# A change to a kernel

A Trainium2 kernel in raw Bass. Each change is traced through the code before it is run; then its result is given, and at the end why.

## The inputs

The reference program's inputs, by name, type and shape:

~~~text
x: float32 [2, 1024, 256]
cond_1024: float32 [2, 256]
L0_cond_weight: float32 [1, 256, 256, 1]
L0_ffn_weight: float32 [256, 256]
L0_ffn_aux_weight1: float32 [256, 256]
L0_ffn_aux_weight2: float32 [256, 256]
L0_ffn_bias: float32 [256]
L1_cond_Wq1: float32 [256, 256]
L1_cond_bq1: float32 [256]
L1_cond_Wq2: float32 [256, 256]
L1_cond_bq2: float32 [256]
L1_cond_Wk1: float32 [256, 256]
L1_cond_bk1: float32 [256]
L1_cond_Wk2: float32 [256, 256]
L1_cond_bk2: float32 [256]
L1_cond_Wv: float32 [512, 256]
L1_cond_bv: float32 [256]
L1_cond_alpha: float32 []
L1_ffn_clip_x: float32 [1]
L1_ffn_clip_down: float32 [1]
L1_ffn_w_gate: float32 [704, 256]
L1_ffn_w_up: float32 [704, 256]
L1_ffn_w_down: float32 [256, 704]
~~~

## The kernel

This version passes the check below. Parts that the changes do not touch are left out, as marked.

~~~python
import math
from contextlib import ExitStack
import concourse.bass as bass
from concourse import mybir
P = 128
B, L, D, I = 2, 1024, 256, 704
DC = D // P
NQ = L // D
TOK = B * L
NT = TOK // P
TPB = L // P
# ... lines 12 to 17 stand in the diff
QMAX = 127.0
MAGIC = 1.5 * 2.0 ** 23
MIX_SCALE = 1.0 / math.sqrt(D)
ATT_SCALE = 1.0 / math.sqrt(D)
# ... lines 22 to 24 left out
I8 = mybir.dt.int8
ALU = mybir.AluOpType
ACT = mybir.ActivationFunctionType
# ... lines 28 to 54 stand in the diff
    ROWS_FIRST = 4
    WARM0 = 30
    AHEAD = 1
    def units_upto(u, on_pool):
        return sum((v in POOL_UNITS) == on_pool for v in range(u + 1))
    def sums(u):
        return 3 if u == 0 else 2 * (u + 1)
    pieces = [(0, 0, "dve", "pool"), (0, 1, "act", "act"), (0, 2, "dve", "pool"), (0, 3, "dve", "pool"),
              (0, 4, "act", "act"), (0, IF, "dve", "dve"),
              (1, 0, "dve", "pool"), (1, 1, "act", "act"), (1, 2, "dve", "pool"), (1, 3, "dve", "pool"),
              (1, 4, "act", "pool"), (1, IF, "dve", "pool"),
              (2, 0, "dve", "pool"), (2, 1, "act", "act"), (2, 2, "dve", "pool"), (2, 3, "dve", "pool"),
# ... lines 67 to 72 stand in the diff
        return sum(q[3] == engine for q in pieces[:pieces.index(piece) + 1])
    with ExitStack() as ctx:
        def sb(name, shape, dt, scope=ctx):
            return scope.enter_context(nc.sbuf_tensor(name, shape, dt))
        def sem(name):
            return ctx.enter_context(nc.semaphore(name))
        ident = sb("ident", [P, P], F32)
        identb = sb("identb", [P, P], BF16)
        ones = sb("ones", [P, P], F32)
        rows = sb("rows", [16, P], F32)
# ... lines 83 to 87 left out
        VW = D + 2
# ... lines 89 to 94 left out
        downT = sb("downT", [P, IC, D], BF16)
        on_s = sb("on_s", [P, 2, D], F32)
        ybc = on_s
        tcol = sb("tcol", [P, NT], F32)
        amax = sb("amax", [P, NT], F32)
# ... lines 100 to 104 left out
        spread = sb("spread", [P, P], F32)
        x1T = sb("x1T", [P, NH, DC, HALF], F32)
        with ExitStack() as scope:
# ... lines 108 to 115 stand in the diff
        outT = sb("outT", [P, DC, TOK], F32)
        with ExitStack() as scope:
            wl = sb("wl", [P, DC, D], F32, scope)
            wmix = sb("wmix", [P, B, DC, D], F32, scope)
# ... lines 120 to 129 left out
        with ExitStack() as scope:
            wgn = sb("wgn", [P, IC, D], F32, scope)
            wun = sb("wun", [P, IC, D], F32, scope)
            wdn = sb("wdn", [P, DC, I], F32, scope)
# ... lines 134 to 136 left out
        sb("hold_weights", [P, 2 * IC * D + DC * I + IC * D // 2], F32)
        with ExitStack() as scope:
            xh = sb("xh", [P, B, DC, NQ * D], F32R, scope)
# ... lines 140 to 154 stand in the diff
            hq = sb("hq", [P, IF, TOK], BF16, scope)
            hqr = sb("hqr", [P, L], BF16, scope)
            xq = sb("xq", [P, DC, TOK], BF16, scope)
            xi = sb("xi", [P, DC, TOK], I8, scope)
            hi8 = sb("hi8", [P, IF, TOK], I8, scope)
            hir = sb("hir", [P, L], I8, scope)
# ... lines 161 to 173 stand in the diff
        for name, n in (("ss", 4), ("s2", 4), ("rt", 4), ("r0", 4), ("t0", 4), ("dn", 4), ("ucol", 2), ("wbcol", 2),
                        ("q1", 4), ("prod", 4), ("bb", 2), ("bb0", 1), ("za", 2), ("zn", 2), ("ea", 2), ("se", 2),
                        ("re", 2), ("nap", 2), ("coef", 2), ("xs", 8), ("xsum", 4), ("vx", 4), ("vc", 4),
                        ("rcol", 4), ("ew", 2), ("sg", 2), ("sg127", 2), ("mx", 2), ("m2", 2), ("nb", 2), ("ls", 4),
# ... lines 178 to 182 left out
        def col(name, i=0, n=1):
            a = cs[name][0] + i
            return small[:, a:a + n]
        def flat(t):
            return t.rearrange("p a b -> p (a b)")
        ld_rows, ld_scal, ld_y, ld_mix = sem("ld_rows"), sem("ld_scal"), sem("ld_y"), sem("ld_mix")
        ld_x = [[sem(f"ld_x{b}{c}") for c in range(DC)] for b in range(B)]
        ld_a1, ld_a2, ld_wf = sem("ld_a1"), sem("ld_a2"), sem("ld_wf")
        ld_qk, ld_v, ld_q1, ld_ffn = sem("ld_qk"), sem("ld_v"), sem("ld_q1"), sem("ld_ffn")
        zeroed, ident_ready, ones_ready = sem("zeroed"), sem("ident_ready"), sem("ones_ready")
# ... lines 193 to 203 left out
        za_ready, ea_ready = sem("za_ready"), sem("ea_ready")
        wv_ready = sem("wv_ready")
        ct_ps, cth_ready, ctl_ready = sem("ct_ps"), sem("cth_ready"), sem("ctl_ready")
        xT_ps, h_ps, tanh_ready = sem("xT_ps"), sem("h_ps"), sem("tanh_ready")
        x1T_ready, x1h_ready, x1l_ready = sem("x1T_ready"), sem("x1h_ready"), sem("x1l_ready")
        q0_ps = sem("q0_ps")
        qh_ready, ql_ready = sem("qh_ready"), sem("ql_ready")
# ... lines 211 to 218 stand in the diff
        pool_step, dve_step = sem("pool_step"), sem("dve_step")
        am_ready, amT_ps = sem("am_ready"), sem("amT_ps")
# ... lines 221 to 237 left out
        def half(n):
            return slice((n % 2) * HALF, (n % 2 + 1) * HALF)
# ... lines 240 to 245 stand in the diff
            return full[:, i, s] if i < IF else short[:, s]
        def x_piece(t, n, c):
            return t[:, c, n * HALF:(n + 1) * HALF]
# ... lines 249 to 284 left out
        def _(act):
# ... lines 286 to 289 left out
            def copy(dst, src, ready):
                act.activation(dst, src, ACT.Copy).then_inc(ready, 1)
# ... lines 292 to 338 left out
            act.wait_ge(za_ready, 3)
            for b in range(B):
                act.activation(col("ea", b), col("za", b), ACT.Exp, bias=col("zn", b)).then_inc(ea_ready, 1)
            act.wait_ge(ld_scal, 48)
            act.activation(col("ew", 0, 2), scal[:, 1:3], ACT.Exp, scale=-1.0).then_inc(sige_ready, 1)
            layer0_out(1)
            mixed_hi(3)
            act.wait_ge(wv_ready, 2)
# ... lines 347 to 388 stand in the diff
                    if kind == "down":
                        act.activation(downT[:, :, c * P:(c + 1) * P],
                                       src[:, 0:IC * P].rearrange("p (i n) -> p i n", i=IC),
                                       ACT.Copy).then_inc(misc_used, 1)
# ... lines 393 to 423 stand in the diff
            copy(x_piece(xq, 0, 1), x_piece(xi, 0, 1), xq_act)
            act.wait_ge(xi_dve, 2)
            copy(x_piece(xq, 1, 0), x_piece(xi, 1, 0), xq_act)
            act.wait_ge(scales_ready, 1)
            def silu(u, s=slice(0, L)):
                act.activation(sil[:, u % 4, s], flat(ps[:, 4 * (u % 2):4 * (u % 2) + 2, :])[:, s], ACT.Silu,
                               scale=gus[:, units[u][0]:units[u][0] + 1]).then_inc(sil_ready, 1)
            def up_copy(u):
# ... lines 432 to 435 left out
                act.activation(upc[:, m % 2, :], flat(ps[:, 4 * (u % 2) + 2:4 * (u % 2) + 4, :]), ACT.Copy,
                               scale=gus[:, up_row:up_row + 1]).then_inc(upc_ready, 1)
# ... lines 438 to 454 left out
            for q in pieces:
                if q[2] == "act":
                    act.activation(piece_of(hi8, hir, q), piece_of(hid, hidr, q), ACT.Copy,
                                   scale=col("ih")).then_inc(rounded["act"], 1)
# ... lines 459 to 465 left out
        def _(dve):
            steps = [0]
            def link(ins):
                steps[0] += 1
                ins.then_inc(dve_step, 1)
                dve.wait_ge(dve_step, steps[0])
# ... lines 472 to 477 stand in the diff
                dve.tensor_tensor(wmix[:, k // DC, k % DC, :], wl[:, k % DC, :], ybc[:, k // DC, :],
                                  ALU.mult).then_inc(v_ready, 1)
            for k in range(1, B * DC, 2):
                dve.wait_ge(v_ready, B * DC)
                w = wmix[:, k // DC, k % DC, :]
                dve.scalar_tensor_tensor(out=outT[:, 0, k * D:(k + 1) * D], in0=w, scalar=1.0, in1=w, op0=ALU.mult,
                                         op1=ALU.mult, accum_out=col("ss", k)).then_inc(ss_ready, 1)
            dve.wait_ge(ss_ready, B * DC)
            dve.tensor_scalar(col("s2", 0, 4), col("ss", 0, 4), MIX_SCALE * MIX_SCALE, 1e-8, ALU.mult,
                              ALU.add).then_inc(s2_ready, 1)
# ... lines 488 to 494 left out
            for k in range(B * DC):
                w = wmix[:, k // DC, k % DC, :]
                dve.tensor_scalar(w, w, col("dn", k), None, ALU.mult).then_inc(w_ready, 1)
# ... lines 498 to 528 left out
            dve.tensor_copy(col("ucol", 0, 4), ps[:, 7, 0:4]).then_inc(vec_ready, 1)
# ... lines 530 to 568 left out
            def rank_one_vectors():
# ... lines 570 to 572 left out
                for b in range(B):
                    into = [col(v, 0, 4).rearrange("p (c b) -> p c b", b=B)[:, :, b] for v in ("vx", "vc")]
                    dve.tensor_scalar(into[0], col("xsum", b * DC, DC), col("nap", b), None,
                                      ALU.mult).then_inc(vxc_ready, 1)
                    dve.tensor_scalar(into[1], cols[:, C_COND + b * DC:C_COND + (b + 1) * DC], col("coef", b), None,
# ... lines 578 to 585 stand in the diff
            for c in range(DC):
                query_lo(0, c, ps[:, c, :])
            layer0_add(3)
# ... lines 589 to 619 stand in the diff
                wn, at_col, n = ((wgn, 0, IC // 2), (wun, IC, IC // 2), (wdn, 2 * IC, DC // 2))[k]
                s = slice(at_col + part * n, at_col + (part + 1) * n)
                link(dve.tensor_reduce(wmax[:, s], wn[:, part * n:(part + 1) * n, :], X_AXIS, ALU.max,
# ... lines 623 to 672 stand in the diff
            dve.reciprocal(col("ix"), col("sx")).then_inc(ix_ready, 1)
            dve.wait_ge(ix_ready, 1)
            def x_round(n, c):
                dve.tensor_scalar(x_piece(xi, n, c), x_piece(outT, n, c), col("ix"), None,
                                  ALU.mult).then_inc(xi_dve, 1)
# ... lines 678 to 682 left out
            dve.tensor_scalar(gus[:], wsc[:, 0:12], col("sx"), None, ALU.mult).then_inc(scales_ready, 1)
# ... lines 684 to 746 left out
        def _(pool):
# ... lines 748 to 756 left out
            def x_lo(b, c, ready):
                pool.wait_ge(xh_ready, DC * b + c + 1)
                pool.tensor_tensor(xl[:, b, c, :], xn[:, b, c, :], xh[:, b, c, :].bitcast(F32),
                                   ALU.subtract).then_inc(ready, 1)
            for m, (at_row, v) in enumerate(vectors):
                if m == ROWS_FIRST:
                    x_lo(0, 0, xl1_ready)
                pool.dma_start(rows[at_row:at_row + v.shape[0], :], v).then_inc(ld_rows, 16)
            for n, s in enumerate((alpha, clip_x, clip_down)):
                pool.dma_start(scal[:, n:n + 1],
                               s.rearrange("(a b) -> a b", a=1).broadcast_to([P, 1])).then_inc(ld_scal, 16)
            steps = [0]
            def link(ins):
                steps[0] += 1
                ins.then_inc(pool_step, 1)
                pool.wait_ge(pool_step, steps[0])
            def x1_lo(n):
                for c in range(DC):
                    pool.wait_ge(x1h_ready, n * DC + c + 1)
                    pool.tensor_tensor(x1l[:, n // 2, c, half(n)], x1T[:, n, c, :],
                                       x1h[:, n // 2, c, half(n)].bitcast(F32), ALU.subtract).then_inc(x1l_ready, 1)
            for c in range(DC):
# ... lines 779 to 789 stand in the diff
                    link(pool.tensor_scalar(w, w, MAGIC + QMAX, MAGIC - QMAX - 1.0, ALU.min, ALU.max))
# ... lines 791 to 796 stand in the diff
                pool.tensor_copy(x_piece(xq, n, c), x_piece(xi, n, c)).then_inc(xq_pool, 1)
            for m, u in enumerate(POOL_UNITS):
                pool.wait_ge(sil_ready, u + 2)
                pool.wait_ge(upc_ready, m + 1)
                pool.tensor_tensor(hidden(u), upc[:, m % 2, :], sil[:, u % 4, :], ALU.mult).then_inc(hid_pool, 1)
# ... lines 802 to 808 left out
        def _(pe):
            def square_T(bank, w):
                for i in range(DC):
                    for o in range(DC):
                        last = pe.transpose(ps[:, bank, i * D + o * P:i * D + (o + 1) * P], w[:, o, i * P:(i + 1) * P],
# ... lines 814 to 824 left out
            def three_passes(dst, operands, before=None):
                passes = [p for ah, al, bh, bl in operands for p in ((ah, bh), (ah, bl), (al, bh))]
                for n, (a, b) in enumerate(passes):
                    if before:
                        before(n)
                    last = pe.matmul(dst, a, b, start=(n == 0), stop=(n == len(passes) - 1))
                return last
# ... lines 832 to 921 left out
            def query(g, c, bank):
                b = g // 2
                pe.wait_ge(x1l_ready, DC * (g + 1))
# ... lines 925 to 927 left out
            pe.wait_ge(ctl_ready, DC * NH)
            pe.wait_ge(gl_ready, 1)
            for c in range(DC):
                query(0, c, c).then_inc(q0_ps, 1)
            x_T(3)
            project(3)
            def value(v, bank):
                b, t = v // TPB, slice((v % TPB) * P, (v % TPB + 1) * P)
                if v % 4 == 0:
# ... lines 937 to 1001 stand in the diff
                dst = ps[:, own_bank.get((kind, c), MISC), :].bitcast(BF16)
                for i in range(IC):
                    if k < 2:
                        m = P if i < IF else IREST
                        last = pe.transpose(dst[:, i * P:i * P + m], w8[k][0:m, i * D + c * P:i * D + (c + 1) * P],
                                            identb[0:m, 0:m])
                    elif i < IF:
                        last = pe.transpose(dst[:, i * P:(i + 1) * P], w8[k][:, c * I + i * P:c * I + (i + 1) * P],
                                            identb[:])
                    else:
                        pe.transpose(dst[:, i * P:(i + 1) * P], w8[k][:, (c + 1) * I - P:(c + 1) * I], identb[:])
                        last = pe.transpose(dst[0:IREST, i * P:(i + 1) * P], w8[k][:, (c + 1) * I - IREST:(c + 1) * I],
# ... lines 1014 to 1041 stand in the diff
                    for k in range(DC):
                        for n, (w, v) in enumerate(((wvf[:, DC + k, :], "vx"), (wvf[:, k, :], "vc"))):
# ... lines 1044 to 1071 stand in the diff
                for side in range(1 if i < IF else 2):
                    lo, m = (0, P) if i < IF else (side * IREST, IREST)
                    t = t0 + side * L + a * HALF
                    h = t // HALF
# ... lines 1076 to 1081 left out
                    for c in range(DC):
                        last = pe.matmul(ps[lo:lo + m, 4 * k + 2 * g + a, :], (gateT, upT)[g][:, c, i * P:i * P + m],
                                         xq[:, c, t:t + HALF], start=(c == 0), stop=(c == DC - 1))
                return last.then_inc(up_ps if g else gate_ps, 1)
            def up_read(u):
# ... lines 1087 to 1093 stand in the diff
                for u in range(2):
                    for g in range(2):
                        if u == 1 and g == 0 and a == 0:
                            pe.wait_ge(misc_used, misc_reads(misc_order[-1]))
                        ffn_half(u, g, a)
            def gate(u):
# ... lines 1100 to 1159 left out
def kernel(**inputs):
# ... lines 1161 to 1165 left out
    for name in INPUTS:
# ... lines 1167 to 1170 left out
        args.append(nc.dram_tensor(f"in_{name}", a.shape, mybir.dt.from_np(a.dtype), kind="ExternalInput").ap())
    args.append(nc.dram_tensor("result", (B, L, D), F32, kind="ExternalOutput").ap())
# ... lines 1173 to 1175 left out
~~~

## The check

Each version is built for the chip and then run in the instruction-level simulator with its race detector on. The run must end, and the outputs must be finite and agree with the reference within bounds. A version can fail by a data race, a semaphore race, a deadlock, NaN or inf, wrong values, a read of memory that it has not written, or a refusal by the build. The simulator fills memory that was never written with NaN and refuses most reads of bytes that still belong to an earlier tile.

## Change 1, to the kernel above

~~~diff
--- before.py
+++ after.py
@@ -12,6 +12,9 @@
 HALF = 512
 NH = TOK // HALF
 NG = NH
+QP = 256
+NP = TOK // QP
+PPB = L // QP
 IF = I // P
 IREST = I - IF * P
 IC = IF + 1
@@ -28,27 +31,23 @@
 X_AXIS = mybir.AxisListType.X
 assert 2 * IREST == P and DC == 2 and B == 2
 def misc_schedule():
-    extra = {}
+    after_scores = {}
     for g in range(1, NG):
         for c in range(DC):
-            extra[4 * (g - 1) + 1 + c] = [("query", g, c)]
-    extra[1].insert(0, ("rank", 0))
-    for j, v in ((3, 12), (4, 13), (7, 14), (8, 15)):
-        extra[j] = [("value", v)]
-    extra[11], extra[12], extra[13] = [("gate", 0)], [("gate", 1)], [("up", 0)]
-    order = []
-    for j in range(NT):
-        if j >= 3:
-            order.append(("out", j - 3))
-        order += extra.get(j, [])
-    order += [("out", NT - 3), ("out", NT - 2), ("out", NT - 1), ("down", 0), ("down", 1), ("up", 1)]
-    return extra, order
+            after_scores[2 * (g - 1) + c] = ("query", g, c)
+    after_attend = {4: ("gate", 0), 5: ("gate", 1), 6: ("up", 0)}
+    order = [("rank", 0), after_scores[0], after_scores[1]]
+    for g in range(2, NP):
+        order.append(("out", g - 2))
+        order += [t[g] for t in (after_scores, after_attend) if g in t]
+    at_end = [("up", 1), ("out", NP - 2), ("down", 0), ("down", 1), ("tile", 0), ("tile", 1)]
+    return after_scores, after_attend, at_end, order + at_end
 def build_block(nc, x, cond, mix_w, l0_w, l0_a1, l0_a2, l0_bias, wq1, bq1, wq2, bq2, wk1, bk1, wk2, bk2,
                 wv, bv, alpha, clip_x, clip_down, w_gate, w_up, w_down, out):
-    extra, misc_order = misc_schedule()
+    after_scores, after_attend, at_end, misc_order = misc_schedule()
     misc_at = {item: n for n, item in enumerate(misc_order)}
     def misc_reads(item):
-        return sum(i[0] not in ("query", "value", "rank") for i in misc_order[:misc_at[item] + 1])
+        return sum(i[0] not in ("query", "rank") for i in misc_order[:misc_at[item] + 1])
     units = [(i, tp * L) for tp in range(B) for i in range(IF)] + [(IF, 0)]
     NU = len(units)
     POOL_UNITS = [1, 3, 5, 7, 9]
@@ -67,6 +66,10 @@
               (2, 4, "act", "pool"),
               (3, 0, "dve", "pool"), (3, 1, "act", "act"), (3, 2, "dve", "pool"), (3, 3, "dve", "pool"),
               (3, 4, "act", "act")]
+    def low_half_on(g, k):
+        return "dve" if k == 3 or (g == NP - 1 and k > 0) else "pool"
+    def low_halves(g, k, engine):
+        return sum(low_half_on(i, j) == engine for i in range(g + 1) for j in range(4) if (i, j) <= (g, k))
     def rounded_upto(piece, engine):
         return sum(q[2] == engine for q in pieces[:pieces.index(piece) + 1])
     def widened_upto(piece, engine):
@@ -108,8 +111,8 @@
             xn = sb("xn", [P, B, DC, NQ * D], F32, scope)
         with ExitStack() as scope:
             yst = sb("yst", [P, NH, DC, HALF], F32, scope)
-        prob = sb("prob", [P, 2, L], F32)
-        pth = sb("pth", [P, 2, TPB, P], F32R)
+        prob = sb("prob", [P, TPB, QP], F32)
+        pth0 = sb("pth0", [P, TPB, QP], F32R)
         with ExitStack() as scope:
             cth = sb("cth", [P, 2, DC, HALF], F32R, scope)
             ctl = sb("ctl", [P, 2, DC, HALF], F32R, scope)
@@ -140,15 +143,19 @@
             xl = sb("xl", [P, B, DC, NQ * D], F32R, scope)
             x1h = sb("x1h", [P, B, DC, L], F32R, scope)
             x1l = sb("x1l", [P, B, DC, L], F32R, scope)
-            vh = sb("vh", [P, NT, D], F32R, scope)
-            vl = sb("vl", [P, NT, D], F32R, scope)
+            vh = sb("vh", [P, NT, VW], F32R, scope)
+            vl = sb("vl", [P, NT, VW], F32R, scope)
             with ExitStack() as inner:
                 wTh = sb("wTh", [P, B, DC, D], F32R, inner)
                 wTl = sb("wTl", [P, B, DC, D], F32R, inner)
                 mh = sb("mh", [P, DC, D], F32R, inner)
                 ml = sb("ml", [P, DC, D], F32R, inner)
             with ExitStack() as inner:
-                ptl = sb("ptl", [P, 2, TPB, P], F32R, inner)
+                ptl = sb("ptl", [P, 2, TPB, QP], F32R, inner)
+        pth = [pth0, xh[:, 1].rearrange("p c n -> p (c n)").rearrange("p (k q) -> p k q", k=TPB)]
+        maxima = downT.rearrange("p i d -> p (i d)").bitcast(F32)
+        kmax = maxima[:, 0:2 * QP].rearrange("p (h q) -> p h q", h=2)
+        qmax = maxima[:, 2 * QP:3 * QP]
         with ExitStack() as scope:
             hid = sb("hid", [P, IF, TOK], F32, scope)
             hidr = sb("hidr", [P, L], F32, scope)
@@ -161,13 +168,10 @@
             sil = sb("sil", [P, 4, L], F32, scope)
             upc = sb("upc", [P, 2, L], F32, scope)
         ps = ctx.enter_context(nc.psum_tensor("ps", [P, 8, HALF], F32))
-        MISC = 7
-        own_bank = {("out", NT - 1): 6, ("down", 0): 4, ("down", 1): 5, ("up", 1): 7}
-        def attended(j):
-            return ps[:, 6, (j % 2) * D:(j % 2 + 1) * D] if j < NT - 1 else ps[:, 3, 0:D]
-        def probT_bank(j, a):
-            return a + (4 if j < NT - 1 else 0)
-        EARLY_V = 12
+        MISC, MAXB = 7, 6
+        own_bank = {("up", 1): 1, ("down", 0): 2, ("down", 1): 3, ("tile", 0): MAXB, ("tile", 1): 0}
+        def value_bank(v):
+            return (4, 5, 7)[v % 3]
         AMAX_BANK, HMAX_BANK = 1, 5
         cs = {}
         at = 0
@@ -211,8 +215,9 @@
         v_ps, vh_ready, vl_ready = sem("v_ps"), sem("vh_ready"), sem("vl_ready")
         vxc_ready, rcol_ready = sem("vxc_ready"), sem("rcol_ready")
         misc_ps, misc_used = sem("misc_ps"), sem("misc_used")
-        s_ps, nb_ready, p_ready = sem("s_ps"), sem("nb_ready"), sem("p_ready")
-        t_ps, pth_ready, ptl_ready = sem("t_ps"), sem("pth_ready"), sem("ptl_ready")
+        s_ps, kmax_ready, kmaxT_ps = sem("s_ps"), sem("kmax_ready"), sem("kmaxT_ps")
+        top_ready, top_ps, d_ready, p_ready = sem("top_ready"), sem("top_ps"), sem("d_ready"), sem("p_ready")
+        pth_ready, ptl_ready = sem("pth_ready"), {e: sem(f"ptl_ready_{e}") for e in ("dve", "pool")}
         o_ps, o_ready = sem("o_ps"), sem("o_ready")
         sige_ready = sem("sige_ready")
         winv_ready, w8_ready = sem("winv_ready"), sem("w8_ready")
@@ -240,6 +245,10 @@
         def hidden(u):
             i, t = units[u]
             return hid[:, i, t:t + L] if i < IF else hidr[:]
+        def queries(t, g, k):
+            return t[:, 0, k, (g // 2) % 2 * HALF + g % 2 * QP:(g // 2) % 2 * HALF + (g % 2 + 1) * QP]
+        def query_group(t, g, c):
+            return t[:, 0, c, half(g)]
         def piece_of(full, short, piece):
             n, i = piece[:2]
             s = slice(n * HALF, (n + 1) * HALF)
@@ -347,42 +356,40 @@
             for c in range(DC):
                 copy(wvh[:, c, 0:D], wvf[:, DC + c, :], wv_ready)
             def query_hi(g, c, src):
-                act.activation(xh[:, g // 2, c, half(g)], src, ACT.Identity, bias=col("ucol", c)).then_inc(qh_ready, 1)
+                act.activation(query_group(xh, g, c), src, ACT.Identity, bias=col("ucol", c)).then_inc(qh_ready, 1)
             layer0_out(2)
             for c in range(DC):
                 act.wait_ge(q0_ps, c + 1)
                 query_hi(0, c, ps[:, c, :])
             layer0_out(3)
             def value_hi(v, bank):
-                copy(vh[:, v, :], ps[:, bank, 0:D], vh_ready)
-            def softmax(j):
-                act.wait_ge(nb_ready, j + 1)
-                if j >= 2:
-                    act.wait_ge(t_ps, 2 * (j - 1))
-                if j >= 4:
-                    act.wait_ge(o_ready, j - 3)
-                act.activation(prob[:, j % 2, :], ps[:, 2 * (j % 2):2 * (j % 2) + 2, :], ACT.Exp,
-                               bias=col("nb", j % 2), scale=ATT_SCALE,
-                               accum_out=col("ls", j % 4)).then_inc(p_ready, 1)
-            def probT_hi(j):
-                for a in range(2):
-                    act.wait_ge(t_ps, 2 * j + a + 1)
-                    if j >= 2:
-                        act.wait_ge(o_ps, j - 1)
-                    copy(pth[:, j % 2, a * 4:(a + 1) * 4, :], ps[:, probT_bank(j, a), :], pth_ready)
-            def out_hi(j):
-                act.wait_ge(misc_ps, misc_at[("out", j)] + 1)
+                copy(vh[:, v, 0:D], ps[:, bank, 0:D], vh_ready)
+            def softmax(g):
+                for k in range(4):
+                    act.wait_ge(d_ready, 4 * g + k + 1)
+                    act.activation(prob[:, 2 * k:2 * k + 2, :], prob[:, 2 * k:2 * k + 2, :], ACT.Exp,
+                                   scale=ATT_SCALE).then_inc(p_ready, 1)
+                    if k == 0 and g >= 2:
+                        act.wait_ge(o_ps, 2 * (g - 1))
+                    act.wait_ge(p_ready, 4 * g + k + 1)
+                    copy(pth[g % 2][:, 2 * k:2 * k + 2, :], prob[:, 2 * k:2 * k + 2, :], pth_ready)
+            def out_hi(item):
+                act.wait_ge(misc_ps, misc_at[item] + 1)
                 act.wait_ge(rcol_ready, DC)
+                kind, n = item
+                g, tiles = (n, 2) if kind == "out" else (NP - 1, 1)
+                at_token = g * QP + (0 if kind == "out" else n * P)
+                src = ps[:, own_bank.get(item, MISC), 0:tiles * D].rearrange("p (t c q) -> p t c q", t=tiles, c=DC)
                 for c in range(DC):
-                    ins = act.activation(outT[:, c, j * P:(j + 1) * P], ps[:, own_bank.get(("out", j), MISC), c * P:(c + 1) * P], ACT.Identity,
-                                         bias=col("rcol", c * B + j // TPB))
+                    ins = act.activation(outT[:, c, at_token:at_token + tiles * P].rearrange("p (t q) -> p t q", t=tiles),
+                                         src[:, :, c, :], ACT.Identity, bias=col("rcol", c * B + g // PPB))
                 ins.then_inc(misc_used, 1)
             def extra_read(item):
                 act.wait_ge(misc_ps, misc_at[item] + 1)
                 if item[0] == "query":
                     query_hi(item[1], item[2], ps[:, MISC, :])
-                elif item[0] == "value":
-                    value_hi(item[1], MISC)
+                elif item[0] in ("out", "tile"):
+                    out_hi(item)
                 else:
                     src = ps[:, own_bank.get(item, MISC), :].bitcast(BF16)
                     kind, c = item
@@ -393,31 +400,23 @@
                     else:
                         act.activation((gateT if kind == "gate" else upT)[:, c, :], src[:, 0:I],
                                        ACT.Copy).then_inc(misc_used, 1)
-            for v in range(EARLY_V):
-                if v == 4:
-                    softmax(0)
+            for v in range(NT):
                 act.wait_ge(v_ps, v + 1)
-                value_hi(v, 4 + (v + 2) % 4)
+                value_hi(v, value_bank(v))
+            extra_read(after_scores[0])
+            softmax(0)
+            extra_read(after_scores[1])
             softmax(1)
-            for j in range(1, NT):
-                if j >= 2:
-                    probT_hi(j - 2)
-                if j >= 3:
-                    out_hi(j - 3)
-                if j >= 2:
-                    softmax(j)
-                for item in extra.get(j, []):
-                    if item[0] != "rank":
-                        extra_read(item)
-            probT_hi(NT - 2)
-            probT_hi(NT - 1)
-            out_hi(NT - 3)
+            for g in range(2, NP):
+                extra_read(("out", g - 2))
+                if g in after_scores:
+                    extra_read(after_scores[g])
+                softmax(g)
+                if g in after_attend:
+                    extra_read(after_attend[g])
             act.activation(col("junk"), ones[:, 0:1], ACT.Silu)
-            for item in misc_order[misc_at[("out", NT - 2)]:]:
-                if item[0] == "out":
-                    out_hi(item[1])
-                else:
-                    extra_read(item)
+            for item in at_end:
+                extra_read(item)
             act.wait_ge(ix_ready, 1)
             act.activation(x_piece(xi, 0, 1), x_piece(outT, 0, 1), ACT.Copy, scale=col("ix")).then_inc(xi_act, 1)
             act.wait_ge(xi_act, 1)
@@ -472,6 +471,10 @@
             def low(dst, src, hi, ready):
                 dve.tensor_tensor(dst, src, hi.bitcast(F32), ALU.subtract).then_inc(ready, 1)
             dve.memset(ones[:], 1.0).then_inc(ones_ready, 1)
+            dve.wait_ge(ones_ready, 1)
+            pairs = ones[:, 0:2 * NT].rearrange("p (v n) -> p v n", n=2)
+            dve.tensor_copy(vh[:, :, D:VW], pairs).then_inc(ones_ready, 1)
+            dve.tensor_scalar(vl[:, :, D:VW], pairs, 0.0, None, ALU.mult).then_inc(ones_ready, 1)
             dve.wait_ge(ld_y, 16)
             dve.wait_ge(ld_mix, 16)
             for k in range(B * DC):
@@ -578,8 +581,8 @@
                                       ALU.mult).then_inc(vxc_ready, 1)
             def query_lo(g, c, src):
                 dve.wait_ge(qh_ready, g * DC + c + 1)
-                dve.scalar_tensor_tensor(out=xl[:, g // 2, c, half(g)], in0=src, scalar=col("ucol", c),
-                                         in1=xh[:, g // 2, c, half(g)].bitcast(F32), op0=ALU.add,
+                dve.scalar_tensor_tensor(out=query_group(xl, g, c), in0=src, scalar=col("ucol", c),
+                                         in1=query_group(xh, g, c).bitcast(F32), op0=ALU.add,
                                          op1=ALU.subtract).then_inc(ql_ready, 1)
             layer0_add(2)
             broadcast_softmax()
@@ -589,31 +592,50 @@
             def value_lo(v, bank):
                 dve.wait_ge(vh_ready, v + 1)
                 dve.tensor_scalar(tcol[:, v:v + 1], ps[:, bank, D:D + 1], col("bb0"), None, ALU.add)
-                low(vl[:, v, :], ps[:, bank, 0:D], vh[:, v, :], vl_ready)
-            def row_max(j):
-                dve.wait_ge(s_ps, j + 1)
-                if j >= 2:
-                    dve.wait_ge(p_ready, j - 1)
-                link(dve.tensor_reduce(col("mx", j % 2), flat(ps[:, 2 * (j % 2):2 * (j % 2) + 2, :]), X_AXIS, ALU.max))
-                link(dve.tensor_tensor(col("m2", j % 2), col("mx", j % 2), tcol[:, j:j + 1], ALU.add))
-                dve.tensor_scalar(col("nb", j % 2), col("m2", j % 2), tcol[:, j:j + 1], -ATT_SCALE, ALU.subtract,
-                                  ALU.mult).then_inc(nb_ready, 1)
-            def probT_lo(j):
-                for a in range(2):
-                    dve.wait_ge(pth_ready, 2 * j + a + 1)
-                    low(flat(ptl[:, j % 2, a * 4:(a + 1) * 4, :]), ps[:, probT_bank(j, a), :],
-                        flat(pth[:, j % 2, a * 4:(a + 1) * 4, :]), ptl_ready)
-            def attention_out(j):
-                dve.wait_ge(p_ready, j + 1)
-                link(dve.reciprocal(col("rl", j % 2), col("ls", j % 4)))
-                dve.wait_ge(o_ps, j + 1)
-                if j >= 2:
-                    dve.wait_ge(misc_ps, misc_at[("out", j - 2)] + 1)
-                dve.tensor_scalar(on_s[:, j % 2, :], attended(j), col("rl", j % 2), None,
-                                  ALU.mult).then_inc(o_ready, 1)
-            def out_max(j):
-                dve.wait_ge(misc_used, misc_reads(("out", j)))
-                dve.tensor_reduce(amax[:, j:j + 1], outT[:, :, j * P:(j + 1) * P], mybir.AxisListType.XY, ALU.max,
+                low(vl[:, v, 0:D], ps[:, bank, 0:D], vh[:, v, 0:D], vl_ready)
+            def key_max(g, h):
+                dve.wait_ge(s_ps, 2 * g + h + 1)
+                ins = dve.tensor_reduce(kmax[:, h, :], flat(ps[:, 2 * h:2 * h + 2, :]).rearrange("p (k q) -> p q k", k=4),
+                                        X_AXIS, ALU.max)
+                if h:
+                    link(ins)
+                    dve.tensor_tensor(kmax[:, 0, :], kmax[:, 0, :], kmax[:, 1, :], ALU.max).then_inc(kmax_ready, 1)
+            def query_max(g):
+                t = tcol[:, 2 * g:2 * g + 2]
+                dve.wait_ge(kmaxT_ps, g + 1)
+                link(dve.tensor_reduce(col("mx", 0, 2), ps[:, MAXB, 0:QP].rearrange("p (t k) -> p t k", t=2), X_AXIS,
+                                       ALU.max))
+                link(dve.tensor_tensor(col("m2", 0, 2), col("mx", 0, 2), t, ALU.add))
+                dve.tensor_tensor(col("nb", 0, 2), col("m2", 0, 2), t, ALU.subtract).then_inc(top_ready, 1)
+            def distances(g):
+                dve.wait_ge(top_ps, g + 1)
+                link(dve.tensor_copy(qmax, ps[:, MAXB, QP:2 * QP]))
+                for k in range(4):
+                    if g >= 1:
+                        e = low_half_on(g - 1, k)
+                        dve.wait_ge(ptl_ready[e], low_halves(g - 1, k, e))
+                    dve.tensor_tensor(prob[:, 2 * k:2 * k + 2, :], ps[:, k, :].rearrange("p (k q) -> p k q", k=2),
+                                      qmax.unsqueeze(1).broadcast_to([P, 2, QP]), ALU.subtract).then_inc(d_ready, 1)
+            def prob_lo(g):
+                for k in range(4):
+                    if low_half_on(g, k) == "dve":
+                        dve.wait_ge(pth_ready, 4 * g + k + 1)
+                        low(ptl[:, g % 2, 2 * k:2 * k + 2, :], prob[:, 2 * k:2 * k + 2, :],
+                            pth[g % 2][:, 2 * k:2 * k + 2, :], ptl_ready["dve"])
+            def attention_out(g, tiles=(0, 1)):
+                dve.wait_ge(o_ps, 2 * g + tiles[-1] + 1)
+                for t in tiles:
+                    link(dve.reciprocal(col("rl", t), ps[:, 4 + t, D:D + 1]))
+                if g >= 1:
+                    dve.wait_ge(misc_ps, misc_at[("out", g - 1)] + 1)
+                for t in tiles:
+                    dve.tensor_scalar(on_s[:, t, :], ps[:, 4 + t, 0:D], col("rl", t), None,
+                                      ALU.mult).then_inc(o_ready, 1)
+            def out_max(item):
+                kind, n = item
+                at_token, width, to = (n * QP, QP, n) if kind == "out" else ((NP - 1) * QP + n * P, P, NP - 1 + n)
+                dve.wait_ge(misc_used, misc_reads(item))
+                dve.tensor_reduce(amax[:, to:to + 1], outT[:, :, at_token:at_token + width], mybir.AxisListType.XY, ALU.max,
                                   apply_absolute_value=True).then_inc(am_ready, 1)
             def ffn_weight_scales(k, part):
                 dve.wait_ge(ld_ffn, 16 * 7)
@@ -623,50 +645,57 @@
                                        apply_absolute_value=True))
                 link(dve.tensor_scalar(wsc[:, s], wmax[:, s], 1.0 / QMAX, None, ALU.mult))
                 dve.reciprocal(winv[:, s], wsc[:, s]).then_inc(winv_ready, 1)
-            for v in range(EARLY_V):
-                value_lo(v, 4 + (v + 2) % 4)
-                if v == 3:
-                    dve.wait_ge(vl_ready, 2)
-                    row_max(0)
+            def extra_lo(item):
+                dve.wait_ge(misc_ps, misc_at[item] + 1)
+                query_lo(item[1], item[2], ps[:, MISC, :])
+            for v in range(NT):
+                if v == 4:
+                    key_max(0, 0)
+                    key_max(0, 1)
+                value_lo(v, value_bank(v))
                 if v == 7:
                     rank_one_vectors()
+                if v == 9:
+                    dve.wait_ge(vl_ready, 2)
+                    query_max(0)
             dve.wait_ge(misc_ps, misc_at[("rank", 0)] + 1)
             for c in range(DC):
                 dve.scalar_tensor_tensor(out=col("rcol", c * B, B), in0=col("coef", 0, 2),
                                          scalar=cols[:, C_BV + c:C_BV + c + 1],
                                          in1=ps[:, MISC, 2 * c:2 * c + 2],
                                          op0=ALU.mult, op1=ALU.add).then_inc(rcol_ready, 1)
-            row_max(1)
-            for j in range(1, NT):
-                items = [i for i in extra.get(j, []) if i[0] in ("query", "value")]
-                def extra_lo(item):
-                    dve.wait_ge(misc_ps, misc_at[item] + 1)
-                    if item[0] == "query":
-                        query_lo(item[1], item[2], ps[:, MISC, :])
-                    else:
-                        value_lo(item[1], MISC)
-                if j in (2, EARLY_V):
-                    dve.wait_ge(vl_ready, EARLY_V if j == 2 else NT)
-                if j >= 2:
-                    probT_lo(j - 2)
-                    row_max(j)
-                if j >= 3:
-                    out_max(j - 3)
-                if j >= 2:
-                    attention_out(j - 2)
-                for item in items:
-                    extra_lo(item)
-                if 3 <= j < 9:
-                    ffn_weight_scales((j - 3) // 2, (j - 3) % 2)
-            probT_lo(NT - 2)
-            probT_lo(NT - 1)
-            out_max(NT - 3)
-            attention_out(NT - 2)
-            attention_out(NT - 1)
-            out_max(NT - 2)
-            out_max(NT - 1)
-            dve.wait_ge(am_ready, NT)
-            dve.tensor_reduce(col("am"), amax[:], X_AXIS, ALU.max).then_inc(am_ready, 1)
+            distances(0)
+            extra_lo(after_scores[0])
+            key_max(1, 0)
+            prob_lo(0)
+            dve.wait_ge(vl_ready, NT)
+            for g in range(1, NP):
+                if g >= 2:
+                    key_max(g, 0)
+                key_max(g, 1)
+                if g in after_scores:
+                    extra_lo(after_scores[g])
+                query_max(g)
+                distances(g)
+                if g < NP - 1:
+                    attention_out(g - 1)
+                    prob_lo(g)
+                    if g >= 2:
+                        out_max(("out", g - 2))
+                    if g <= 3:
+                        ffn_weight_scales(g - 1, 0)
+                        ffn_weight_scales(g - 1, 1)
+                else:
+                    prob_lo(g)
+                    attention_out(g - 1)
+                    out_max(("out", g - 2))
+            attention_out(NP - 1, (0,))
+            out_max(("out", NP - 2))
+            attention_out(NP - 1, (1,))
+            for t in range(2):
+                out_max(("tile", t))
+            dve.wait_ge(am_ready, NP + 1)
+            dve.tensor_reduce(col("am"), amax[:, 0:NP + 1], X_AXIS, ALU.max).then_inc(am_ready, 1)
             dve.wait_ge(amT_ps, 1)
             link(dve.tensor_scalar(spread[:], ps[:, AMAX_BANK, 0:P], col("sg127", 0), None, ALU.mult, ALU.max,
                                    accum_out=col("sx")))
@@ -779,11 +808,12 @@
                 x_lo(1, c, xl1_ready)
             for n in range(NH):
                 x1_lo(n)
-            for k, wn in enumerate((wgn, wun, wdn)):
+            def ffn_weight(k, rows):
+                wn = (wgn, wun, wdn)[k]
                 pool.wait_ge(winv_ready, 2 * (k + 1))
                 if k == 1:
                     pool.wait_ge(w8_ready, IC)
-                for i in range(IC if k < 2 else DC):
+                for i in rows:
                     j = k * IC + i
                     w = wn[:, i, :]
                     link(pool.tensor_scalar(w, w, winv[:, j:j + 1], MAGIC, ALU.mult, ALU.add))
@@ -791,6 +821,19 @@
                     width = D if k < 2 else I
                     pool.tensor_scalar(w8[k][:, i * width:(i + 1) * width], w, -MAGIC, 1.0, ALU.add,
                                        ALU.mult).then_inc(w8_ready, 1)
+            def prob_lo(g):
+                for k in range(4):
+                    if low_half_on(g, k) == "pool":
+                        pool.wait_ge(pth_ready, 4 * g + k + 1)
+                        pool.tensor_tensor(ptl[:, g % 2, 2 * k:2 * k + 2, :], prob[:, 2 * k:2 * k + 2, :],
+                                           pth[g % 2][:, 2 * k:2 * k + 2, :].bitcast(F32),
+                                           ALU.subtract).then_inc(ptl_ready["pool"], 1)
+            for g in range(NP):
+                prob_lo(g)
+                if 1 <= g < NP - 1:
+                    k, part = (g - 1) // 2, (g - 1) % 2
+                    n = (IC if k < 2 else DC) // 2
+                    ffn_weight(k, range(part * n, (part + 1) * n))
             pool.wait_ge(ix_ready, 1)
             for m, (n, c) in enumerate([(1, 1)] + [(n, c) for n in range(2, NH) for c in range(DC)]):
                 pool.wait_ge(xi_dve, m + 3)
@@ -937,65 +980,73 @@
                     pe.wait_ge(x1l_ready, DC * (v // 4 + 1))
                 return three_passes(ps[:, bank, 0:VW], [(x1h[:, b, k, t], x1l[:, b, k, t], wvh[:, k, :], wvl[:, k, :])
                                                         for k in range(DC)])
-            def scores(j):
-                b, t = j // TPB, slice((j % TPB) * P, (j % TPB + 1) * P)
-                pe.wait_ge(ql_ready, DC * (j // 4 + 1))
-                if j == 0:
-                    pe.wait_ge(x1l_ready, DC * 2)
-                if j < 2:
+            def scores(g, midway=None):
+                b = g // PPB
+                pe.wait_ge(ql_ready, DC * (g // 2 + 1))
+                pe.wait_ge(x1l_ready, DC * 2 * (b + 1))
+                if g == 0:
                     pe.wait_ge(tanh_ready, DC * NH)
-                else:
-                    pe.wait_ge(p_ready, j - 1)
-                for a in range(2):
-                    s = slice(a * HALF, (a + 1) * HALF)
-                    last = three_passes(ps[:, 2 * (j % 2) + a, :],
-                                        [(xh[:, b, k, t], xl[:, b, k, t], x1h[:, b, k, s], x1l[:, b, k, s])
-                                         for k in range(DC)])
-                last.then_inc(s_ps, 1)
-            def prob_T(j):
-                pe.wait_ge(p_ready, j + 1)
-                for a in range(2):
-                    if j == 0:
-                        pe.wait_ge(vl_ready, EARLY_V)
-                    elif j < NT - 1:
-                        pe.wait_ge(ptl_ready, 2 * j + a - 1)
-                    for k in range(4):
-                        last = pe.transpose(ps[:, probT_bank(j, a), k * P:(k + 1) * P],
-                                            prob[:, j % 2, (4 * a + k) * P:(4 * a + k + 1) * P], ident[:])
-                    last.then_inc(t_ps, 1)
-            def attend(j):
-                b = j // TPB
-                if j >= 2:
-                    pe.wait_ge(o_ready, j - 1)
-                if j % TPB == 0:
-                    pe.wait_ge(vl_ready, max(TPB * (b + 1), EARLY_V))
-                pe.wait_ge(ptl_ready, 2 * j + 1)
-                def before(n):
-                    if n == 12:
-                        pe.wait_ge(ptl_ready, 2 * j + 2)
-                three_passes(attended(j),
-                             [(pth[:, j % 2, k, :], ptl[:, j % 2, k, :], vh[:, b * TPB + k, :], vl[:, b * TPB + k, :])
-                              for k in range(TPB)], before).then_inc(o_ps, 1)
+                for k in range(TPB):
+                    if g >= 1 and k % 2 == 0:
+                        pe.wait_ge(d_ready, 4 * (g - 1) + k // 2 + 1)
+                    if midway and k == 4:
+                        midway()
+                    t = slice(k * P, (k + 1) * P)
+                    last = three_passes(ps[:, k // 2, k % 2 * QP:(k % 2 + 1) * QP],
+                                        [(x1h[:, b, c, t], x1l[:, b, c, t], queries(xh, g, c), queries(xl, g, c))
+                                         for c in range(DC)])
+                    if k % 4 == 3:
+                        last.then_inc(s_ps, 1)
+            def key_max_T(g):
+                pe.wait_ge(kmax_ready, g + 1)
+                for t in range(2):
+                    last = pe.transpose(ps[:, MAXB, t * P:(t + 1) * P], kmax[:, 0, t * P:(t + 1) * P], ident[:])
+                last.then_inc(kmaxT_ps, 1)
+            def spread_top(g):
+                pe.wait_ge(top_ready, g + 1)
+                for t in range(2):
+                    last = pe.transpose(ps[:, MAXB, QP + t * P:QP + (t + 1) * P], col("nb", t).broadcast_to([P, P]),
+                                        ident[:])
+                last.then_inc(top_ps, 1)
+            def attend(g, also=None):
+                b = g // PPB
+                if g == 0:
+                    pe.wait_ge(vl_ready, NT)
+                    pe.wait_ge(ones_ready, 3)
+                for t in range(2):
+                    if g >= 1:
+                        pe.wait_ge(o_ready, 2 * (g - 1) + t + 1)
+                    def before(n):
+                        if t == 0 and n % 6 == 0:
+                            e = low_half_on(g, n // 6)
+                            pe.wait_ge(ptl_ready[e], low_halves(g, n // 6, e))
+                        if also and (t, n) in also:
+                            also[(t, n)]()
+                    q = slice(t * P, (t + 1) * P)
+                    three_passes(ps[:, 4 + t, 0:VW],
+                                 [(pth[g % 2][:, k, q], ptl[:, g % 2, k, q], vh[:, b * TPB + k, :], vl[:, b * TPB + k, :])
+                                  for k in range(TPB)], before).then_inc(o_ps, 1)
             def misc_turn(item):
                 if misc_at[item] == 0:
-                    pe.wait_ge(vl_ready, EARLY_V - 2)
+                    pe.wait_ge(vl_ready, NT)
                     return
                 kind, *at_ = [i for i in misc_order[:misc_at[item]] if i not in own_bank][-1]
                 if kind == "query":
                     pe.wait_ge(ql_ready, DC * at_[0] + at_[1] + 1)
-                elif kind == "value":
-                    pe.wait_ge(vl_ready, at_[0] + 1)
                 elif kind == "rank":
                     pe.wait_ge(rcol_ready, DC)
                 else:
                     pe.wait_ge(misc_used, misc_reads((kind, *at_)))
-            def out_T(j):
-                if ("out", j) not in own_bank:
-                    misc_turn(("out", j))
-                pe.wait_ge(o_ready, j + 1)
-                for c in range(DC):
-                    last = pe.transpose(ps[:, own_bank.get(("out", j), MISC), c * P:(c + 1) * P], on_s[:, j % 2, c * P:(c + 1) * P], ident[:])
-                last.then_inc(misc_ps, 1)
+            def out_T(item):
+                kind, n = item
+                g, tiles = (n, (0, 1)) if kind == "out" else (NP - 1, (n,))
+                pe.wait_ge(o_ready, 2 * g + tiles[-1] + 1)
+                for m, t in enumerate(tiles):
+                    for c in range(DC):
+                        at_col = m * D + c * P
+                        last = pe.transpose(ps[:, own_bank.get(item, MISC), at_col:at_col + P],
+                                            on_s[:, t, c * P:(c + 1) * P], ident[:])
+                return last
             def ffn_weight_T(kind, c):
                 k = {"gate": 0, "up": 1, "down": 2}[kind]
                 pe.wait_ge(w8_ready, {"gate": IC, "up": 2 * IC, "down": 2 * IC + DC}[kind])
@@ -1014,28 +1065,29 @@
                                             identb[:])
                 return last
             def do_extra(item):
-                if own_bank.get(item, MISC) == MISC:
+                if item not in own_bank:
                     misc_turn(item)
+                elif item[0] in ("up", "down"):
+                    pe.wait_ge(d_ready, 4 * (NP - 1) + own_bank[item] + 1)
                 if item[0] == "query":
                     last = query(item[1], item[2], MISC)
-                elif item[0] == "value":
-                    last = value(item[1], MISC)
+                elif item[0] in ("out", "tile"):
+                    last = out_T(item)
                 elif item[0] == "rank":
                     last = rank_columns()
                 else:
                     last = ffn_weight_T(*item)
                 last.then_inc(misc_ps, 1)
-            for v in range(EARLY_V):
-                if v == 0:
-                    pe.wait_ge(wv_ready, 8)
-                    pe.wait_ge(za_ready, 3)
-                if v == 2:
-                    pe.wait_ge(x1T_ready, DC * NH)
-                if v in (4, 8):
-                    scores(v // 4 - 1)
-                if v >= 4:
-                    pe.wait_ge(vl_ready, v - 3)
-                value(v, 4 + (v + 2) % 4).then_inc(v_ps, 1)
+            def values(vs):
+                for v in vs:
+                    if v == 0:
+                        pe.wait_ge(wv_ready, 8)
+                        pe.wait_ge(za_ready, 3)
+                    if v == 1:
+                        pe.wait_ge(x1T_ready, DC * NH)
+                    if v >= 3:
+                        pe.wait_ge(vl_ready, v - 2)
+                    value(v, value_bank(v)).then_inc(v_ps, 1)
             def rank_columns():
                 pe.wait_ge(vxc_ready, 2 * B)
                 for m in range(DC):
@@ -1044,28 +1096,26 @@
                             last = pe.matmul(ps[:, MISC, 2 * m:2 * m + 2], w[:, m * P:(m + 1) * P], col(v, k * B, B),
                                              start=(k == 0 and n == 0), stop=(k == DC - 1 and n == 1))
                 return last
-            for j in range(1, NT):
-                if j >= 2:
-                    scores(j)
-                if j >= 3:
-                    out_T(j - 3)
-                items = extra.get(j, [])
-                if j >= 2:
-                    attend(j - 2)
-                for item in items[:1]:
-                    do_extra(item)
-                prob_T(j - 1)
-                for item in items[1:]:
-                    do_extra(item)
-            prob_T(NT - 1)
-            out_T(NT - 3)
-            attend(NT - 2)
-            attend(NT - 1)
-            for item in misc_order[misc_at[("out", NT - 2)]:]:
-                if item[0] == "out":
-                    out_T(item[1])
-                else:
-                    do_extra(item)
+            values(range(4))
+            scores(0)
+            values(range(4, 9))
+            key_max_T(0)
+            values(range(9, 13))
+            spread_top(0)
+            values(range(13, NT))
+            do_extra(("rank", 0))
+            do_extra(after_scores[0])
+            for g in range(1, NP):
+                scores(g, (lambda: do_extra(("out", g - 2))) if g >= 2 else None)
+                if g in after_scores:
+                    do_extra(after_scores[g])
+                attend(g - 1, {(0, 15): lambda: key_max_T(g), (1, 3): lambda: spread_top(g)})
+                if g in after_attend:
+                    do_extra(after_attend[g])
+            for item in at_end[:-2]:
+                do_extra(item)
+            attend(NP - 1, {(1, 12): lambda: do_extra(("tile", 0))})
+            do_extra(("tile", 1))
             def ffn_half(u, g, a):
                 i, t0 = units[u]
                 k = u % 2
@@ -1087,7 +1137,7 @@
                 return (upc_ready, units_upto(u, True)) if u in POOL_UNITS else multiplied(u)
             def spread_max(column, bank):
                 return pe.transpose(ps[:, bank, 0:P], column.broadcast_to([P, P]), ident[:])
-            pe.wait_ge(am_ready, NT + 1)
+            pe.wait_ge(am_ready, NP + 2)
             spread_max(col("am"), AMAX_BANK).then_inc(amT_ps, 1)
             keep_warm(0, 14)
             for a in range(2):
~~~

### Trace

1. Hunks in order.
 - QP=256, NP=8, PPB=4; new misc schedule.
 - `low_half_on`/`low_halves` split the low-part work between DVE and Pool.
 - `prob` and `pth0` are reshaped; `vh`/`vl` widen to VW=258; `ptl` doubles.
 - `pth[1]` aliases `xh[:, 1]`; `kmax`/`qmax` alias `downT`.
 - Banks: scores 0-3, attend 4-5, maxima 6, misc 7; values rotate over 4, 5, 7.
 - New semaphores: kmax, kmaxT, top, d, and ptl per engine.
 - ACT softmax, outputs and tail; DVE maxima, distances, low parts and out_max; Pool low parts and split weights; PE transposed scores, attend and values.

2. Space. `xh`, `xl`, `x1h`, `x1l` take 4*16384 = 65536 B. `vh` and `vl` take 2*16*258*4 = 33024 B. `ptl` takes 2*8*256*4 = 16384 B, above its inner sibling's 12288. The sum is 114944 B. The sibling scope holds hid 40960, hidr 4096, hq 20480, hqr 2048, xq 8192, xi 4096, hi8 10240, hir 1024, sil 16384 and upc 8192, which is 115712 B. The scope's peak does not grow. `prob` and `pth0` remain 8 KiB each.

3. Aliases. `downT` has 6*256 bf16, or 768 fp32, exactly 3*QP. Can ACT overwrite `qmax` through ("down", 0) while `distances(7)` reads it? PE's wait for bank 2 is only d_ready 31, but ACT has first passed `act.wait_ge(d_ready, 4 * g + k + 1)` = 32 in softmax(7). `kmax` was last read by `key_max_T(7)`, before top_ps 8. `xh[:, 1]` has 2*1024 = 8*256 words; softmax(1) writes it well after the layer-0 products that fed the scores.

4. Misc order: rank, q10, q11, out0, q20, out1, q21, out2, q30, gate0, out3, q31, gate1, out4, up0, out5, then up1, out6, down0, down1, tile0, tile1. PE runs out(g-2) midway in `scores(g)`, the query next, and the gate after attend. ACT reads in that same order. `misc_ps` and `misc_used` counts agree. ("out", 6) uses bank 7 and waits for out5's read, since up1 owns bank 1.

5. Queries share `xh[:, 0]`. Group 2 overwrites half 0 after `do_extra` at g=2, behind scores(0) and (1) on PE. scores(2) and (3) read half 1. Group 3 overwrites half 1 at g=4 and 5, after them. scores(4) waits ql_ready 6, matching q21 at g=3.

6. Start of attention. PE emits values 0-3, scores(0), values 4-8, key_max_T(0), values 9-12, spread_top(0), then the rest. DVE does both key maxima before value_lo(4). PE value(4) needs only vl_ready 2, and value(8) needs 6. DVE reaches query_max(0) after value_lo(9); kmaxT_ps is already issued. PE value(12) needs vl_ready 10, which is met. No cycle.

7. Loop, g=1: scores(1) waits d_ready 1..4 from distances(0). attend(0) waits at n=0, 6, 12, 18 for low parts; three passes per key tile make six per pair. Its k=3 part is DVE's `prob_lo(0)`, before the loop. (0,15) transposes `kmax`, whose producer waits s_ps 4, already issued. (1,3) lets distances(1) go. For g=4 the same chain holds: softmax(4) needs o_ps 6, from attend(2). At g=7, attend(6) waits o_ready 11 and 12, supplied at DVE g=6.

8. Slot reuse. `pth[g % 2]` and `ptl[:, g % 2]` are rewritten after `act.wait_ge(o_ps, 2 * (g - 1))`, the end of attend(g-2); both low writers follow pth_ready. `prob` is rewritten after the per-engine ptl count: g=1, k=2 needs pool 3, and k=3 needs dve 1. `on_s` waits for the previous out transpose. Each semaphore in the ptl dictionary has one incrementing engine.

9. PSUM groups. A score bank holds two key tiles, accumulated one after the other, so the second start clears bits of a finished group only. The PSUM page of the Trainium skill says starting clears the bank's bits and keeps its data. Interleaved transposes during attend land in bank 6 while the open group is in 4 or 5. key_max_T(g) follows kmax_ready, after DVE's linked `qmax` copy, so bank 6 does not meet DVE's read.

10. Denominator and values. `pairs` is [P,16,2]; `vh` columns D:VW become 1 and `vl` zero, and attend(0) waits ones_ready 3. `ps[:, 4 + t, D:D + 1]` is thus the sum. Key position is bank k//2, column k%2*QP in scores, key_max and distances alike. `distances` has one PSUM input and one SBUF input. The maximum over key tiles, then over transposed columns, gives the per-query top. Output columns m*D+c*P match the ACT rearrangement.

11. Tail. up1, down0 and down1 wait d_ready 30, 31, 32 for banks 1, 2, 3; tile1 in bank 0 follows them. attention_out(7,(0,)) needs misc_ps of out6, issued before attend(7). tile0 at (1,12) waits o_ready 15, after o_ps 15. `amax` gets columns 0..6, 7 and 8: am_ready reaches 9, then 10 = NP+2. FFN banks 0-3 open after that, which implies all ACT reads ended.

12. Weights. Pool takes gate rows at g=1,2, up rows at 3,4 and down rows at 5,6. winv counts 2, 4, 6 arrive from DVE at g=1,2,3; Pool's low part precedes its weight work, so distances(g+1) is not starved in a cycle.

13. Value banks. Formerly values 0,1 used banks 6,7 and the wait x1T_ready 8 stood before bank 4 at v=2. Now v=0 writes bank 4 before that wait, which stands at `if v == 1:` before bank 5. Does x_T(3) or project(3) leave bank 4 being read by DVE? Their bank choice is in omitted lines. The printed waits at v=0 are wv_ready 8, za_ready 3 and the early x1l_ready. This stays open; it would be a data race if layer 0's last group used bank 4.

14. Weighing. Counts, slots, banks, order and space close on the printed lines. The one exposed place is value(0) in bank 4, with nothing printed that proves a collision. The riskiest access that does close is ACT's write of `downT` over `qmax`, closed by softmax(7)'s wait for d_ready 32. The forecast is a pass, with a data race on bank 4 as the main alternative.

Verdict before the run: it passes the check (chance of passing: 62 in 100).

### Result

The version failed with a data race.

~~~text
PsumBankConflict: PSUM bank conflict (core 0): DVE READ(ps) and the earlier PE WRITE(ps) both use PSUM bank 4, partitions 0-31, and nothing orders them: the earlier instruction is PE instruction #275 and engine DVE is only synchronized with PE instructions through #268.
Prior Instruction I-1698 :  PE Matmult wait:S[x1l_ready]>=2 out=[dt.float32@ps_set+2048:[[4096, 128], [1, 258]]] in=[dt.float32r@wvh_set:[[516, 128], [1, 258]], dt.float32r@x1h_set:[[4096, 128], [1, 128]]] start_tensor_calc=True stop_tensor_calc=False tile_size=(128, 128) tile_position=(0, 0) 
Current Instruction I-639 : DVE TensorScalarPtr wait:S[tanh_ready]>=7 out=[dt.float32@x1T_set+3072:[[4096, 128], [1, 512]], dt.float32@small_set+59:[[160, 128], [1, 1]]] in=[dt.float32@ps_set+2048:[[4096, 128], [1, 512]], 1, dt.float32@x1T_set+3072:[[4096, 128], [1, 512]]] op0=AluOpType.mult reverse0=False op1=AluOpType.add reverse1=False apply_transpose=False is_tensor_scalar_addr=False is_scalar_tensor_tensor=True is_tensor_tensor_scan=False negate_second_output=False  update:S[x1T_ready]++1
~~~

## Trying a fix

Step 13 left this open: bank 4 is `ps_set+2048`. DVE's read, waiting `tanh_ready` 7 and writing `x1T_set+3072` (group 3, c = 0), meets value(0), PE #275. The `x1T_ready` wait belongs before value(0), not before value(1).

~~~diff
--- before.py
+++ after.py
@@ -1084,5 +1084,4 @@
                         pe.wait_ge(wv_ready, 8)
                         pe.wait_ge(za_ready, 3)
-                    if v == 1:
                         pe.wait_ge(x1T_ready, DC * NH)
                     if v >= 3:
~~~

With `x1T_ready` 8 awaited under `if v == 0:`, every layer-0 addition has read its bank before value(0) writes bank 4. DVE issues `layer0_add(3)` before any `value_lo`, and PE issues `project(3)` before the values, so no cycle arises. No count or space changes. The rest of the attention schedule ran behind this fault and was never checked; its printed counts and slots close, so the remaining risk is a second fault hidden there. Chance of passing: 85 in 100.

The patched version passed the check.

The run confirms that the `x1T_ready` wait before value(0) closes the race and that nothing behind it fails the check; the patched version was not run on a chip. It cures the fault, and the new value banks stay. Value(0) can no longer overlap the last layer-0 additions.

## Why change 1 failed

The rule is the PSUM page's in the Trainium skill: two engines on one bank and quadrant at once collide, raise an error and can return wrong data. Before the change the wait for the reader's own semaphore stood ahead of the first value in bank 4, and PE's program order did the rest. The change moved value(0) into bank 4 and left the wait at value(1), so nothing ordered value(0)'s first matmul against the layer-0 read of group 3, c = 0. A late DVE read could also find the value product. A chip would be exposed too.

The trace in hindsight. Step 13 found the exact place and the right mechanism, then left it open, and step 14 passed it because there was "nothing printed that proves a collision". The removed lines did point to one. They write value(0) and value(1) through `value(v, 4 + (v + 2) % 4)`, in banks 6 and 7, and hold the wait for `x1T_ready` until `if v == 2:`, the first value in bank 4. A wait placed exactly there suggests that bank 4 is still in use by layer 0's reader. Step 13 had set out both facts and needed only that inference. `x1l_ready` 2 could not stand in, since it reaches only group 0 of four. The other counts rechecked here, the byte sums of step 2, the misc order of step 4 and the `vl_ready` values of step 6, are right.

To carry over. When a change renumbers which PSUM bank each loop trip uses, find the trip that first writes each bank and check that something, such as the wait on the previous phase's reader, still orders that bank's last access ahead of that trip. The wait's old position can hint at which bank it guarded.
